# A change to a kernel

A Trainium2 kernel in raw Bass. Each change is traced through the code before it is run; then its result is given, and at the end why.

## The kernel

This version passes the check below. Parts that the changes do not touch are left out, as marked.

~~~python
from contextlib import ExitStack
import concourse.bass as bass
from concourse import mybir
F32 = mybir.dt.float32
BF16 = mybir.dt.bfloat16
I32 = mybir.dt.int32
U32 = mybir.dt.uint32
ALU = mybir.AluOpType
ACT = mybir.ActivationFunctionType
AX = mybir.AxisListType
ds = bass.ds
P = 128
N = 6250
D = 256
DC = D // P
T = -(-N // P)
LAST = N - (T - 1) * P
Q = 4
EPS = 1e-5
GATHERED = 8
FAR = 1.0e30
class Phase:
    def __init__(self, nc, name):
        self.nc, self.name, self.ctx, self.sems = nc, name, ExitStack(), []
    def __enter__(self):
        return self
    def sb(self, name, shape, dt=F32):
        return self.ctx.enter_context(self.nc.sbuf_tensor(f"{self.name}_{name}", shape, dt))
    def ps(self, name, shape, dt=F32):
        return self.ctx.enter_context(self.nc.psum_tensor(f"{self.name}_{name}", shape, dt))
    def sem(self, name):
        s = self.ctx.enter_context(self.nc.semaphore(f"{self.name}_{name}"))
        self.sems.append(s)
        return s
    gathered = []
    def gathered_sem(self, slot):
        self.sems.append(self.gathered[slot])
        return self.gathered[slot]
# ... lines 39 to 50 left out
def steps(eng, n, stages, lead=4, tail=0, unroll=2, in_order=False):
# ... lines 52 to 70 left out
def wait_free(eng, sem, count, q, need=1):
    if not fixed(q) or count >= need:
        eng.wait_ge(sem, count)
def bc(ap, axis, shape):
    return ap.unsqueeze(axis).to_broadcast(shape)
# ... lines 76 to 79 left out
        made = ph.sem("made")
# ... lines 81 to 105 left out
        self.tiles = -(-(self.cols + T) // (2 * Q)) * 2 * Q
        self.quads = self.tiles // Q
# ... lines 108 to 112 left out
    def __init__(self, nc, ph, L, first, n, slots=(0, 1, 2, 3), unroll=4):
        used = [q for q in range(n) if q % unroll in slots]
        assert len(slots) <= 4 and first + len(used) <= L.quads and unroll in (2, 4)
        self.L, self.first, self.n, self.slots, self.unroll = L, first, n, slots, unroll
        self.uses = [len([q for q in used if q % unroll == s]) for s in slots]
        self.rec = ph.sb("moved", [P, len(slots), 5 * Q], I32)
        self.fetched = [ph.sem(f"fetched{k}") for k in range(len(slots))]
        self.stored = [ph.gathered_sem(4 + k) for k in range(len(slots))]
        self.taken = ph.sem("move_taken")
# ... lines 122 to 135 left out
        self.bound = pool.to_reg(P * self.L.tiles - 1)
# ... lines 137 to 149 left out
    def run(self, block, with_sp=True):
        if with_sp:
            @block.sync
            def _(sp):
                steps(sp, self.n, [(0, self.fetch(sp))], unroll=self.unroll)
                self.fetched_all(sp)
        @block.gpsimd
        def _(pool):
            self.start(pool)
            steps(pool, self.n, [(0, self.move(pool))], unroll=self.unroll)
class Carrier:
    def __init__(self, nc, ph, parts):
        self.parts, self.quads = parts, sum(n for _, _, n in parts)
        self.rec = ph.sb("carried", [P, self.quads, 5 * Q], I32)
        self.fetched = ph.sem("records_fetched")
        self.stored = [ph.gathered_sem(4 + k) for k in range(4)]
        self.taken = ph.sem("records_taken")
    def fetch(self, sp):
        at = 0
        for L, first, n in self.parts:
# ... lines 170 to 173 left out
    def landed(self, sp):
        for k in range(4):
            uses = len(range(k, self.quads, 4))
            if uses:
                sp.wait_ge(self.stored[k], 16 * Q * uses)
# ... lines 179 to 191 left out
    def run(self, block, with_sp=True):
        if with_sp:
            @block.sync
            def _(sp):
                self.fetch(sp)
                self.landed(sp)
        @block.gpsimd
        def _(pool):
            self.start(pool)
            self.move(pool, 0, self.quads)
class Unmoved:
    def __init__(self, lists):
        self.lists, self.next = lists, [0] * len(lists)
    def take(self, quads):
        parts = []
        for k, L in enumerate(self.lists):
# ... lines 208 to 213 left out
    def moved(self, L):
        return self.next[self.lists.index(L)] == L.columns
def make_edges(nc, ctx, L, extra=False):
    sb = lambda n, s, dt: ctx.enter_context(nc.sbuf_tensor(f"{L.name}_{n}", s, dt))
    L.src = sb("src", [P, L.tiles], I32)
    L.dst = sb("dst", [P, L.tiles], F32)
    L.extra = sb("extra", [P, L.tiles], F32) if extra else None
    L.block = sb("block", [1, L.tiles], I32)
# ... lines 222 to 224 left out
        loaded = ph.sem("loaded")
        with nc.Block() as block:
            @block.sync
            def _(sp):
                sp.dma_start(rec[:].rearrange("p t k -> p (t k)"),
                             L.dram.rearrange("(p t) k -> p (t k)", p=P)).then_inc(loaded, 16)
                sp.dma_start(L.block[:], L.block_d).then_inc(loaded, 16)
                sp.wait_ge(loaded, 32)
# ... lines 233 to 240 left out
def count_edges(nc, core, L, src_d, dst_d, attr_d=None, watt_d=None, beside=None, clear=None):
    C, K, TE = L.cols, L.chunk, L.tiles
    G = C // K
# ... lines 244 to 248 left out
    with Phase(nc, f"count_{L.name}") as ph:
        carrier = Carrier(nc, ph, beside) if beside else None
        cq = -(-C // Q)
        W = cq * Q
        src = ph.sb("src", [P, W], I32)
        dst = ph.sb("dst", [P, W], I32)
        di = ph.sb("di", [P, W], I32)
        buck = ph.sb("buck", [P, W])
        far = ph.sb("far", [P, W])
# ... lines 258 to 262 left out
        quads = lambda ap: ap.rearrange("p (c j) -> p c j", j=Q)
        FT = TE // 8
        fill = ph.sb("fill", [P, FT, 4], I32)
        NB = 4
        oh = ph.sb("oh", [P, NB, C], BF16)
        at = ph.sb("at", [P, NB, C])
        same = ph.sb("same", [P, 2, G, K])
        groups = ph.sb("groups", [P, T, G + 1])
        before = ph.sb("before", [P, T, G + 1])
        keep = ph.sb("keep", [P, T, G + 1])
        base = ph.sb("base", [P, T])
# ... lines 274 to 284 left out
        block_sb = ph.sb("block", [1, TE], I32)
# ... lines 286 to 308 left out
        with nc.Block() as block:
# ... lines 310 to 347 left out
            def _(dve):
# ... lines 349 to 411 left out
                for k in range(T):
                    if k >= NB:
                        dve.wait_ge(summed, k - NB + 1)
                    dve.scalar_tensor_tensor(out=by_group(at[:, k % NB, :]), in0=by_group(buck[:, 0:C]),
                                             scalar=float(k), in1=bc(before[:, k, 0:G], 2, [P, G, K]),
                                             op0=ALU.is_equal, op1=ALU.mult).then_inc(looked, 1)
# ... lines 418 to 448 left out
            def _(pe):
# ... lines 450 to 453 left out
                for k in range(T):
                    pe.wait_ge(looked, k + 1)
                    for h in range(2):
                        ins = pe.matmul(place[:, h, 0:C // 2], core.ident[:],
                                        at[:, k % NB, h * (C // 2):(h + 1) * (C // 2)],
# ... lines 459 to 466 left out
                ins.then_inc(blksum, 1)
            @block.gpsimd
            def _(pool):
                pool.iota(slot_i[:], pattern=[[1, TE]], base=0, channel_multiplier=0).then_inc(slots, 1)
                if attr_d is not None:
                    pool.wait_ge(attr_in, 16)
                    for q in range(NA):
                        par = q % AB
                        pool.wait_ge(att_sem[par], 16 * parts_in * (q // AB + 1))
                        pool.tensor_tensor(attr[:, par], attr[:, par], bc(w3[:], 1, [P, AC, 64]), ALU.mult
                                           ).then_inc(weighed, 1)
                if carrier:
# ... lines 479 to 493 stand in the diff
        self.mark(ins)
        self.eng.wait_ge(self.sem, self.first + self.k)
def copy_f(dve, out, in_):
    return dve.tensor_scalar(out, in_, 1.0, None, ALU.mult)
def rows_of(table, t, a=0, b=None):
    return table[ds(t * P, P), a:(table.shape[1] if b is None else b)]
def statistics(nc, core, inp, name, beside=None):
    with Phase(nc, name) as ph:
        st = ph.sb("st", [P, T, 6])
        half = ph.sb("half", [P, T])
        mean = ph.sb("mean", [P, T])
# ... lines 505 to 508 left out
        with nc.Block() as block:
# ... lines 510 to 538 left out
            def _(act):
                act.wait_ge(own2, 8)
                act.activation(sq[:], ve[:], ACT.Sqrt).then_inc(sq_ready, 1)
def normalize(nc, core, out, name, add=True, beside=None):
    with Phase(nc, name) as ph:
        z_ready = ph.sem("z_ready")
        carrier = Carrier(nc, ph, beside) if beside else None
        with nc.Block() as block:
# ... lines 547 to 549 left out
            def _(act):
                def scale(t, par):
                    act.activation(out[:, ds(t, 1), :].rearrange("p o d -> p (o d)"),
                                   core.x[:, ds(t, 1), :].rearrange("p o d -> p (o d)"), ACT.Identity,
                                   bias=core.nmean[:, ds(t, 1)], scale=core.rstd[:, ds(t, 1)]).then_inc(z_ready, 1)
                steps(act, T, [(0, scale)])
# ... lines 556 to 567 left out
        got, turned, copied = [ph.sem(n) for n in ("got", "turned", "copied")]
        pieces = []
        for k, (dst, w) in enumerate(parts):
# ... lines 571 to 574 left out
            def _(sp):
                for k, dst, w, r0, n in pieces:
                    sp.dma_start(raw[0:n, k, :], w[r0:r0 + n, :]).then_inc(got, 16)
# ... lines 578 to 596 left out
def project(nc, core, name, inp, nout, w_loads, w_sb=None, bias_loads=(), affine=None, add_to_x=False,
            stores=(), keep_z=None, to_sbuf=(), att=(), att_loads=(), beside=None):
    with Phase(nc, name) as ph:
        carrier = Carrier(nc, ph, beside) if beside else None
        W = w_sb if w_sb is not None else ph.sb("w", [P, DC, nout])
# ... lines 602 to 608 left out
        bias = ph.sb("bias", [P, nout]) if bias_loads else None
# ... lines 610 to 612 left out
        (loaded, z_raw, aff, z_ready, turned, zt_ready, out_done, evac, own_att, sbuf_done, xadd) = [
            ph.sem(n) for n in ("loaded", "z_raw", "affine", "z_ready", "turned", "zt_ready", "out_done", "evac",
                                "own_att", "sbuf_done", "xadd")]
        st = [ph.sem("stored0"), ph.sem("stored1")]
# ... lines 617 to 742 left out
G4 = 4
S8 = 8
def gather_quad(pool, table, ix, rows, sem, bound):
    for j in range(Q):
        pool.indirect_dma_start(rows[:, j, :], None, table, bass.IndirectOffsetOnAxis(ap=ix[:, j:j + 1], axis=0),
                                bounds_check=bound, oob_is_err=False).then_inc(sem, 16)
def blocks_of(nc, engine, L, q, tiles=Q):
    _, vals = nc.values_load_multi_w_load_instructions(L.block[0:1, ds(q * tiles, tiles)], engines=(engine,),
                                                       min_val=0, max_val=T - 1,
                                                       skip_runtime_bounds_check_because="made below T on chip")
    return vals
def edge_max(nc, core, L, name, heads, table, width, val, best, queries=None, extra=None, kept=None,
             beside=None, along=None, s_out=None):
    H, W, dot = heads, width, queries is not None
    R = table.shape[1] if along is not None else W
    with Phase(nc, name) as ph:
        ix = ph.sb("ix", [P, G4, Q], I32)
        rows = ph.sb("rows", [P, G4, Q, R])
        laid = [ph.sem(f"laid{k}") for k in range(G4)] if along is not None else None
        parts = ph.sb("parts", [P, 2, P], BF16)
        rem = ph.sb("rem", [P, 2, Q * H])
        far = ph.sb("far", [P, G4, Q, P], BF16)
        pt = ph.sb("pt", [P, 2, P], BF16)
        sel = ph.sb("sel", [P, Q * H, P], BF16)
        top = ph.sb("top", [P, Q, H])
        ptp = ph.ps("ptp", [P, P], BF16)
        mx = ph.ps("mx", [P, 4, 512])
# ... lines 770 to 774 left out
        got = [ph.gathered_sem(k) for k in range(G4)]
        s4 = ph.sb("s4", [P, S8, Q, P], BF16)
        s_stored = [ph.sem(f"s_stored{k}") for k in range(S8)] if s_out is not None else None
        minus_far = ph.sb("minus_far", [P, 1])
        if dot:
            st = ph.sb("st", [P, 2, Q, P])
            prod = ph.sb("prod", [P, Q, W])
            stp = ph.ps("stp", [P, Q, P], BF16)
# ... lines 783 to 788 left out
                def lay(q, slot):
                    sp.wait_ge(got[slot], (q - slot) * (16 * Q // G4) + 16 * Q)
                    sp.dma_start(along[:, ds(q * Q, Q), :], rows[:, slot, :, W:R]).then_inc(laid[slot], 16)
# ... lines 792 to 830 left out
                def index(q, slot):
                    wait_free(act, got[slot % G4], (q - slot % G4) * (16 * Q // G4), q)
                    act.copy(ix[:, slot % G4, :], L.src[:, ds(q * Q, Q)]).then_inc(ix_ready, 1)
                def copy_st(q, slot):
                    act.wait_ge(st_turned, q + 1)
                    wait_free(act, q_done, q - 1, q)
                    act.copy(st[:, slot % 2], stp[:]).then_inc(st_ready, 1)
                def copy_pt(q, slot):
                    act.wait_ge(pt_turned, q + 1)
                    wait_free(act, mx_done, (q - 1) * Q, q)
                    act.copy(pt[:, slot % 2, :], ptp[:]).then_inc(pt_ready, 1)
                def exclude(q, slot):
                    act.wait_ge(s_ready, q + 1)
                    wait_free(act, mx_done, (q - 3) * Q, q)
                    act.activation(far[:, slot % G4], s4[:, slot], ACT.Identity, bias=minus_far[:],
                                   scale=FAR).then_inc(far_ready, 1)
# ... lines 847 to 866 left out
                def turn_parts(q, slot):
                    pe.wait_ge(parts_own, (q + 1) * 5)
                    wait_free(pe, pt_ready, q, q)
                    pe.transpose(ptp[:], parts[:, slot % 2, :],
                                 core.ident_b[:]).then_inc(pt_turned, 1)
# ... lines 872 to 967 left out
def edge_sum(nc, core, L, name, acc, width, table=None, heads=0, val=None, ma=None, slope=None,
             scale=1.0, along=None, beside=None, fold=False):
    H, W = heads, width
    HA = H * (2 if slope is not None else 1)
    R = W + H
    with Phase(nc, name) as ph:
        ix = ph.sb("ix", [P, G4, Q], I32)
        assert not fold or (H == 1 and along is not None)
        rows = ph.sb("rows", [P, G4, Q, R if fold else W])
        s4 = ph.sb("s4", [P, G4 if H else S8, Q, P])
        one_set = ph.sem("one_set")
        o = ph.ps("o", [P, Q, 512])
        (ix_ready, taken, s_ready, out_done, acc_own, rows_used) = [ph.sem(n) for n in (
            "ix_ready", "taken", "s_ready", "out_done", "acc_own", "rows_used")]
# ... lines 982 to 989 left out
            st = ph.sb("st", [P, 2, Q, P], BF16)
            wr = ph.sb("weighted", [P, 2, Q, H if fold else R])
            me = ph.sb("me", [P, 2, Q, HA])
# ... lines 993 to 995 left out
            stp = ph.ps("stp", [P, 2, 2 * Q, P], BF16)
            mep = ph.ps("mep", [P, 2, 512])
# ... lines 998 to 1003 left out
        with nc.Block() as block:
# ... lines 1005 to 1036 left out
                def index(q, slot):
                    wait_free(act, got[slot % G4], (q - slot % G4) * (16 * Q // G4), q)
                    act.copy(ix[:, slot % G4, :], L.src[:, ds(q * Q, Q)]).then_inc(ix_ready, 1)
                def copy_st(q, slot):
                    act.wait_ge(st_turned, q + 1)
                    wait_free(act, me_done, q - 1, q)
                    act.copy(st[:, slot % 2], stp[:, slot % 2, 0:Q]).then_inc(st_ready, 1)
# ... lines 1044 to 1108 left out
            def _(dve):
                if H:
                    oe = Own(dve, e_own, e_per)
# ... lines 1112 to 1117 left out
                    hi, mid, lo = (ma_parts[:, :, k, :] for k in range(3))
# ... lines 1119 to 1123 left out
                    if fold:
                        dve.memset(rows[:, :, :, W:R], 1.0).then_inc(one_set, 1)
                def onehot(q, slot):
                    if H:
                        wait_free(dve, st_turned, q - 7, q)
                        wait_free(dve, wide_ready, q - 7, q)
                    else:
                        wait_free(dve, out_done, (q - 7) * Q, q)
                    dve.tensor_tensor((s4b if H else s4)[:, slot], bc(core.row[:], 1, [P, Q, P]),
                                      bc(L.dst[:, ds(q * Q, Q)], 2, [P, Q, P]), ALU.is_equal).then_inc(s_ready, 1)
                def exponent(q, slot):
                    if slope is None:
                        yield
                    dve.wait_ge(me_done, q + 1)
                    wait_free(dve, ex_ready, q - 1, q)
                    oe.at(q)
                    eb, mb, v = e[:, slot % 2], me[:, slot % 2], val[:, ds(q * Q, Q), :]
# ... lines 1141 to 1143 left out
                    oe.wait()
                    if slope is None:
                        oe.mark(dve.tensor_tensor(eb, v, mb, ALU.subtract))
                    else:
                        oe.mark(dve.tensor_tensor(eb, v, mb[:, :, H:], ALU.add))
                        yield
                        oe.wait()
# ... lines 1151 to 1153 left out
                        oe.wait()
                        oe.mark(dve.tensor_tensor(eb, eb, mb[:, :, 0:H], ALU.subtract))
                def weigh(q, slot):
                    yield
                    dve.wait_ge(ex_ready, q + 1)
                    dve.wait_ge(got[slot % G4], (q - slot % G4) * (per_quad // G4) + per_quad)
                    src = rows[:, slot % G4]
                    r = wr[:, slot % 2]
                    c = W // H
                    by_head = lambda ap: ap.rearrange("p q (h c) -> p q h c", h=H)
                    dve.tensor_tensor(by_head(r[:, :, 0:W]), by_head(src), bc(r[:, :, W:R], 3, [P, Q, H, c]),
                                      ALU.mult).then_inc(rows_used, 1)
                def add(q, slot):
                    b = blocks_of(nc, mybir.EngineType.DVE, L, q)
                    for j in range(Q):
                        dve.wait_ge(out_done, q * Q + (j + 1))
                        wait_free(dve, acc_own, q * Q + j, q)
                        a = acc[:, ds(b[j], 1), :]
                        dve.tensor_tensor(a, a, o[:, j, 0:R].unsqueeze(1), ALU.add).then_inc(acc_own, 1)
                        yield
                if H:
                    steps(dve, n, [(0, onehot), (2, exponent)] + [(4, weigh)] * (not fold)
# ... lines 1176 to 1181 stand in the diff
        tb = ph.sb("tb", [P, 2, table.shape[1]]) if table is not None else None
        v = ph.sb("v", [P, 2, D])
        den = ph.sb("den", [P, T, 2 * heads]) if heads else None
        has = ph.sb("has", [P, T, 2]) if select else None
        got = [ph.sem("got0"), ph.sem("got1")]
        own, pre = ph.sem("own"), ph.sem("pre")
        per = 1 + 2 * (heads > 0) + 2 * select
        carrier = Carrier(nc, ph, beside) if beside else None
        with nc.Block() as block:
            if carrier:
                carrier.run(block, with_sp=table is None)
            if table is not None:
                @block.sync
                def _(sp):
                    if carrier:
                        carrier.fetch(sp)
                    def load(t, par):
                        wait_free(sp, own, (t - 1) * per, t)
                        sp.dma_start(tb[:, par, :], rows_of(table, t)).then_inc(got[par], 16)
                    steps(sp, T, [(0, load)])
# ... lines 1202 to 1204 left out
            def _(dve):
# ... lines 1206 to 1214 left out
                def tile(t, par):
# ... lines 1216 to 1218 left out
                    if heads:
                        c = W // heads
                        wait_free(dve, own, t * per - per, t)
# ... lines 1222 to 1224 left out
                        dve.wait_ge(got[par], (t - par) * 8 + 16)
                        own_part = tb[:, par, D:2 * D] if select else tb[:, par, 0:D]
# ... lines 1227 to 1235 left out
class Core:
    def __init__(self, nc, ctx):
        sb = lambda n, s, dt=F32: ctx.enter_context(nc.sbuf_tensor(n, s, dt))
# ... lines 1239 to 1242 left out
        self.row = sb("row", [P, P])
        self.part = sb("part", [P, 1])
        self.ident_b = sb("ident_b", [P, P], BF16)
        self.ident4_b = sb("ident4_b", [P, 4, P], BF16)
        Phase.gathered = [ctx.enter_context(nc.semaphore(f"gathered{k}")) for k in range(GATHERED)]
# ... lines 1248 to 1251 left out
        zeroed, got = ph.sem("zeroed"), ph.sem("got")
        with nc.Block() as block:
            @block.vector
            def _(dve):
                dve.memset(core.x[:, T - 1, :], 0.0).then_inc(zeroed, 1)
            @block.sync
            def _(sp):
                sp.dma_start(core.x[:, 0:T - 1, :], x[0:(T - 1) * P, :].rearrange("(t p) d -> p t d", p=P)).then_inc(got, 16)
                sp.wait_ge(zeroed, 1)
                sp.dma_start(core.x[0:LAST, T - 1, :], x[(T - 1) * P:N, :]).then_inc(got, 16)
                sp.wait_ge(got, 32)
# ... lines 1263 to 1267 left out
            def _(sp):
                sp.dma_start(out[0:(T - 1) * P, :].rearrange("(t p) d -> p t d", p=P), core.x[:, 0:T - 1, :]).then_inc(stored, 16)
                sp.dma_start(out[(T - 1) * P:N, :], core.x[0:LAST, T - 1, :]).then_inc(stored, 16)
                sp.wait_ge(stored, 32)
def fill(nc, name, items):
    with Phase(nc, name) as ph:
        with nc.Block() as block:
            @block.vector
            def _(dve):
                for ap, v in items:
                    dve.memset(ap, v)
def layer0_gnn(nc, core, main, unmoved, w):
    pairs = nc.dram_tensor("pairs", [T * P, 2 * D], F32).ap()
    along = nc.dram_tensor("along", [P, main.tiles, D], F32).ap()
    skip = nc.dram_tensor("skip", [T * P, D], F32).ap()
    with ExitStack() as ctx:
        sb = lambda n, s, dt=F32: ctx.enter_context(nc.sbuf_tensor(n, s, dt))
        acc = sb("l0_acc", [P, T, D + 4])
# ... lines 1286 to 1299 left out
        best = sb("l0_best", [P, T, 4])
        score = sb("l0_score", [P, main.tiles, 4])
# ... lines 1302 to 1317 left out
        sb = lambda n, s, dt=F32: ctx.enter_context(nc.sbuf_tensor(f"{name}_{n}", s, dt))
# ... lines 1319 to 1322 left out
def route(nc, core, R, logits, mode, capacity=None, beside=None):
# ... lines 1324 to 1356 left out
                def _(sp):
                    carrier.fetch(sp)
                    carrier.landed(sp)
            @block.gpsimd
            def _(pool):
                pool.iota(run_i[:], pattern=[[1, runs]], base=0, channel_multiplier=0).then_inc(numbered, 1)
                if carrier:
                    carrier.start(pool)
                    carrier.move(pool, 0, carrier.quads)
# ... lines 1366 to 1374 left out
            def _(pe):
                pe.wait_ge(ranked, 1)
                pe.matmul(pre[:], core.tri[:], flat(both[:]), start=True, stop=True)
                pe.matmul(totp[:], core.ones[:], flat(both[:]), start=True, stop=True).then_inc(counted, 1)
# ... lines 1379 to 1465 left out
        rows = ph.sb("rows", [P, G4, D])
        ix = ph.sb("ix", [P, G4, K], I32)
        staged, taken = [ph.sem(n) for n in ("staged", "taken")]
# ... lines 1469 to 1471 left out
            def _(sp):
                for g in range(G4):
                    sp.wait_ge(put[g], 16 * K * len(range(g, T, G4)))
            @block.scalar
            def _(act):
                def stage(t, slot):
                    wait_free(act, put[slot], (t - slot) * (16 * K // G4), t)
                    act.copy(ix[:, slot, :], R.put[:, ds(t, 1), :].rearrange("p o k -> p (o k)"))
                    act.copy(rows[:, slot, :], z[:, ds(t, 1), :].rearrange("p o d -> p (o d)")).then_inc(staged, 1)
                steps(act, T, [(0, stage)], unroll=G4)
# ... lines 1482 to 1493 left out
def experts(nc, core, R, sorted_rows, results, w1, b1, w2, b2, act_fn, beside=None):
# ... lines 1495 to 1630 left out
            def _(act):
                def stage(t, slot):
                    wait_free(act, got[slot], (t - slot) * (16 * K // G4), t)
                    act.copy(ix[:, slot, :], R.take[:, ds(t, 1), :].rearrange("p o k -> p (o k)")).then_inc(staged, 1)
                steps(act, T, [(0, stage)], unroll=G4)
# ... lines 1636 to 1681 left out
def mixture(nc, core, name, logits, mode, k, z, w1, b1, w2, b2, act_fn, capacity=None, beside=(None, None)):
    with ExitStack() as ctx:
        R = Routing(nc, ctx, name, w1.shape[0], k)
# ... lines 1685 to 1720 left out
def layer3_ffn(nc, core, w):
    E = w["w1"].shape[0]
# ... lines 1723 to 1731 left out
def gat_self(nc, core, acc, ma, own_rows):
    H, C = 4, 4
# ... lines 1734 to 1752 left out
            def _(act):
                act.wait_ge(ready, 1)
                act.activation(flat(ex[:]), flat(ex[:]), ACT.Exp).then_inc(done, 1)
def gat_sum(nc, core, L, acc, kept, ma, s_in, slope):
    H, W = 4, 16
    HA, R, B = 2 * H, W + H, 8
# ... lines 1759 to 1780 left out
            def _(sp):
                def load(q, slot):
                    wait_free(sp, out_done, q - 7, q)
                    sp.dma_start(s8[:, slot], s_in[:, ds(q * B, B), :]).then_inc(s_loaded[slot], 16)
                steps(sp, n, [(0, load)], unroll=S8, lead=8)
# ... lines 1786 to 1813 left out
                def copy_st(q, slot):
                    act.wait_ge(st_turned, q + 1)
                    wait_free(act, me_done, q - 1, q)
                    act.copy(st[:, slot % 2], stp[:, slot % 2]).then_inc(st_ready, 1)
                def expo(q, slot):
                    act.wait_ge(e_own, (q + 1) * 4)
                    wait_free(act, parts_own, (q - 1) * 2, q)
                    act.activation(wr[:, slot % 2, :, W:R], e[:, slot % 2], ACT.Exp).then_inc(ex_ready, 1)
# ... lines 1822 to 1894 left out
def gat_scores(nc, core, acc, scores, w):
    H, C = 4, 4
# ... lines 1897 to 1909 left out
            def _(sp):
                for k, a in enumerate((w["b_gat"], w["ln_gamma"], w["ln_beta"])):
                    sp.dma_start(cst[:, k, :], a.rearrange("(o n) -> o n", o=1).to_broadcast([P, F])
                                 ).then_inc(loaded, 16)
# ... lines 1914 to 1945 left out
            def _(act):
                act.wait_ge(own, 13)
                act.activation(root[:], var[:], ACT.Sqrt).then_inc(rooted, 1)
def layer1_ffn(nc, core, gat, unmoved, w):
    HE = 16
    table = nc.dram_tensor("gat_table", [T * P, 4 + HE], F32).ap()
    onehots = nc.dram_tensor("gat_onehots", [P, gat.tiles, P], BF16).ap()
    with ExitStack() as ctx:
# ... lines 1954 to 1956 left out
        ma = sb("gat_ma", [P, T, 8])
        acc = sb("gat_acc", [P, T, HE + 4])
        own_rows = sb("gat_own", [P, T, 4 + HE])
        statistics(nc, core, core.x, "gat_stat", beside=unmoved.take(3))
        with nc.sbuf_tensor("gat_kept", [P, gat.tiles, 4 + HE], F32) as kept:
            project(nc, core, "gat_proj", core.x, HE, [(0, w["W_gat"])],
                    stores=[(table, "out", 0, HE, 4), (table, a_src, 0, 4, 0)],
                    to_sbuf=[(own_rows[:, :, 4:], 0)],
                    att=[(a_src, 0, 4, 4), (ma[:, :, 4:], 0, 4, 4)],
                    att_loads=[(0, w["att_src"].rearrange("(o h) e -> o (h e)", o=1)),
                               (1, w["att_dst"].rearrange("(o h) e -> o (h e)", o=1))],
                    beside=unmoved.take(gat.columns))
            assert unmoved.moved(gat)
            with ExitStack() as c4:
                make_edges(nc, c4, gat)
                load_edges(nc, gat)
                copy_all(nc, "gat_copy", [(ma[:, :, 0:4], a_src[:]), (own_rows[:, :, 0:4], a_src[:])])
                edge_max(nc, core, gat, "gat_max", 4, table, 4 + HE, kept[:, :, 0:4], ma[:, :, 0:4], kept=kept,
                         s_out=onehots)
                gat_self(nc, core, acc, ma, own_rows)
                gat_sum(nc, core, gat, acc, kept, ma, onehots, 0.2)
        gat_scores(nc, core, acc, scores, w)
        with nc.sbuf_tensor("gat_z", [P, T, D], F32) as z:
            normalize(nc, core, z, "gat_norm", add=False)
            mixture(nc, core, "m1", scores, "top", 2, z, w["W1"], w["b1"], w["W2"], w["b2"], ACT.Gelu)
def copy_all(nc, name, pairs):
    with Phase(nc, name) as ph:
        with nc.Block() as block:
            @block.vector
            def _(dve):
# ... lines 1987 to 2013 stand in the diff
    table = nc.dram_tensor("l3_table", [T * P, D + 4], F32).ap()
    left = nc.dram_tensor("l3_left", [T * P, 4], F32).ap()
    with ExitStack() as ctx:
        sb = lambda n, s, dt=F32: ctx.enter_context(nc.sbuf_tensor(n, s, dt))
        al = sb("l3_al", [P, T, H])
        ar = sb("l3_ar", [P, T, H])
        statistics(nc, core, core.x, "l3_stat")
        project(nc, core, "l3_proj", core.x, D, [(0, w["weight"])],
                stores=[(table, "out", 0, D, 0), (left, al, 0, H, 0), (table, ar, 0, H, D)],
                att=[(al, 0, H, C), (ar, 0, H, C)],
                att_loads=[(0, w["attn_l"].rearrange("(o h) e -> o (h e)", o=1)),
                           (1, w["attn_r"].rearrange("(o h) e -> o (h e)", o=1))])
        with Phase(nc, "l3_mix") as ph:
            idx = ph.sb("idx", [P, T, 2], I32)
            ix = ph.sb("ix", [P, G4, 2], I32)
            rows = ph.sb("rows", [P, G4, D + 4])
# ... lines 2030 to 2035 left out
            zeroed, listed, staged, taken, kept, own, ready, done, mix = [ph.sem(n) for n in (
                "zeroed", "listed", "staged", "taken", "kept", "own", "ready", "done", "mix")]
            got = [ph.gathered_sem(k) for k in range(G4)]
            with nc.Block() as block:
# ... lines 2040 to 2049 left out
                def _(act):
                    act.wait_ge(listed, 64)
                    def stage(t, slot):
                        wait_free(act, got[slot], (t - slot) * 8, t)
# ... lines 2054 to 2057 left out
                    act.activation(alpha[:].rearrange("p t h -> p (t h)"), alpha[:].rearrange("p t h -> p (t h)"),
                                   ACT.Exp).then_inc(done, 1)
                @block.gpsimd
                def _(pool):
                    bound = pool.to_reg(N - 1)
                    def gather(t, slot):
                        wait_free(pool, kept, t - 3, t)
                        pool.wait_ge(staged, t + 1)
                        pool.sem_inc(taken, 1)
                        pool.indirect_dma_start(rows[:, slot, :], None, table,
                                                bass.IndirectOffsetOnAxis(ap=ix[:, slot, 0:1], axis=0),
                                                bounds_check=bound, oob_is_err=False).then_inc(got[slot], 16)
                        pool.indirect_dma_start(lrow[:, slot, :], None, left,
                                                bass.IndirectOffsetOnAxis(ap=ix[:, slot, 1:2], axis=0),
                                                bounds_check=bound, oob_is_err=False).then_inc(got[slot], 16)
# ... lines 2073 to 2107 left out
def gnn_stack_kernel(nc, a, out):
    w = [{k[len(p):]: v for k, v in a.items() if k.startswith(p)} for p in LAYERS]
    E = a["src"].shape[0]
# ... lines 2111 to 2156 left out
~~~

## The check

Each version is built for the chip and then run in the instruction-level simulator with its race detector on. The run must end, and the outputs must be finite and agree with the reference within bounds. A version can fail by a data race, a semaphore race, a deadlock, NaN or inf, wrong values, a read of memory that it has not written, or a refusal by the build. The simulator fills memory that was never written with NaN and refuses most reads of bytes that still belong to an earlier tile.

## Change 1, to the kernel above

~~~diff
--- before.py
+++ after.py
@@ -479,15 +479,15 @@
                     carrier.start(pool)
                     carrier.move(pool, 0, carrier.quads)
 class Own:
-    def __init__(self, eng, sem, per, base=0):
-        self.eng, self.sem, self.per, self.base = eng, sem, per, base
+    def __init__(self, eng, sem, per, base=0, most=None):
+        self.eng, self.sem, self.per, self.base, self.most = eng, sem, per, base, most or per
     def at(self, q):
         self.first, self.k = q * self.per + self.base, 0
         return self
     def mark(self, ins):
         self.k += 1
         ins.then_inc(self.sem, 1)
-        assert self.k <= self.per
+        assert self.k <= self.most
     def wait(self):
         self.eng.wait_ge(self.sem, self.first + self.k)
     def then(self, ins):
@@ -1176,6 +1176,275 @@
                           + [(7 if fold else 6, add)], unroll=S8, lead=8)
                 else:
                     steps(dve, n, [(0, onehot), (3, add)], unroll=S8, lead=8)
+def edge_softmax(nc, core, L, name, table, along, acc, val, zd, slope):
+    n, U, CH, W, G = L.quads, 24, 8, D, 3
+    R = W + 1
+    assert n % CH == 0 and U == CH * G
+    with Phase(nc, name) as ph:
+        ix = ph.sb("ix", [P, G4, Q], I32)
+        rows = ph.sb("rows", [P, G4, Q, table.shape[1]])
+        s4 = ph.sb("s4", [P, U, Q, P], BF16)
+        parts = ph.sb("parts", [P, 2, P], BF16)
+        rem = ph.sb("rem", [P, 2, Q])
+        far = ph.sb("far", [P, G4, Q, P], BF16)
+        pt = ph.sb("pt", [P, 2, P], BF16)
+        sel = ph.sb("sel", [P, Q, P], BF16)
+        minus_far = ph.sb("minus_far", [P, 1])
+        top = ph.sb("top", [P, Q])
+        best = ph.sb("best", [P, T, 1])
+        now = ph.sb("now", [P, G, T, 2])
+        now_parts = ph.sb("now_parts", [P, G, T, 3, 2], BF16)
+        now_rest = ph.sb("now_rest", [P, T, 2])
+        drop = ph.sb("drop", [P, G])
+        fade = ph.sb("fade", [P, G])
+        laid_rows = ph.sb("laid_rows", [P, G4, Q, R])
+        st = ph.sb("st", [P, 2, Q, P], BF16)
+        me = ph.sb("me", [P, 2, Q, 2])
+        e = ph.sb("e", [P, 2, Q, 1])
+        ex = ph.sb("ex", [P, 2, Q, 1])
+        ws = ph.sb("ws", [P, G4, Q, P])
+        BK = 3
+        o = ph.ps("o", [P, BK, 512])
+        mx = ph.ps("mx", [P, 2, 512])
+        stp = ph.ps("stp", [P, 2 * Q, P], BF16)
+        ptp = ph.ps("ptp", [P, 8, P], BF16)[:, 0, :]
+        mep = ph.ps("mep", [P, 512])
+        (made, ix_ready, taken, val_ready, parts_own, far_ready, pt_turned, pt_ready, mx_done, top_own, upd_own,
+         s_ready, refreshed, fade_ready, faded, st_turned, st_ready, me_done, e_own, ex_ready, ws_ready, out_done,
+         acc_own, begun) = [ph.sem(k) for k in (
+             "made", "ix_ready", "taken", "val_ready", "parts_own", "far_ready", "pt_turned", "pt_ready", "mx_done",
+             "top_own", "upd_own", "s_ready", "refreshed", "fade_ready", "faded", "st_turned", "st_ready", "me_done",
+             "e_own", "ex_ready", "ws_ready", "out_done", "acc_own", "begun")]
+        got = [ph.gathered_sem(k) for k in range(G4)]
+        laid = [ph.sem(f"laid{k}") for k in range(G4)]
+        loaded = [ph.sem(f"loaded{k}") for k in range(G4)]
+        landed = lambda q, slot: (q - slot % G4) * (16 * Q // G4) + 16 * Q
+        moved = lambda q, slot: (q - slot % G4) * (16 // G4) + 16
+        with nc.Block() as block:
+            @block.sync
+            def _(sp):
+                def lay(q, slot):
+                    sp.wait_ge(got[slot], landed(q, slot))
+                    sp.dma_start(along[:, ds(q * Q, Q), :], rows[:, slot, :, 0:W]).then_inc(laid[slot], 16)
+                def load(q, slot):
+                    sp.wait_ge(laid[slot], moved(q, slot))
+                    wait_free(sp, out_done, (q - 3) * Q, q)
+                    sp.dma_start(laid_rows[:, slot, :, 0:W], along[:, ds(q * Q, Q), :]).then_inc(loaded[slot], 16)
+                steps(sp, n, [(16, load), (3, lay)], unroll=G4, lead=20)
+            @block.gpsimd
+            def _(pool):
+                pool.memset(minus_far[:], -FAR).then_inc(made, 1)
+                pool.memset(sel[:], 0.0).then_inc(made, 1)
+                for k in range(3):
+                    pool.wait_ge(made, k + 2)
+                    pool.affine_select(out=sel[:], in_=sel[:], compare_op=ALU.not_equal, fill=1.0,
+                                       base=-k * Q, pattern=[[-1, Q], [0, P]],
+                                       channel_multiplier=1).then_inc(made, 1)
+                bound = pool.to_reg(N - 1)
+                def gather(q, slot):
+                    wait_free(pool, val_ready, q - (G4 - 1), q)
+                    wait_free(pool, laid[slot], (q - slot) * (16 // G4), q, G4)
+                    pool.wait_ge(ix_ready, q + 1)
+                    pool.sem_inc(taken, 1)
+                    gather_quad(pool, table, ix[:, slot], rows[:, slot], got[slot], bound)
+                steps(pool, n, [(0, gather)], unroll=G4, lead=8)
+            @block.scalar
+            def _(act):
+                def index(q, slot):
+                    wait_free(act, got[slot % G4], (q - slot % G4) * (16 * Q // G4), q)
+                    act.copy(ix[:, slot % G4, :], L.src[:, ds(q * Q, Q)]).then_inc(ix_ready, 1)
+                def exclude(q, slot):
+                    act.wait_ge(s_ready, q + 1)
+                    wait_free(act, mx_done, (q - 3) * Q, q)
+                    act.activation(far[:, slot % G4], s4[:, slot], ACT.Identity, bias=minus_far[:],
+                                   scale=FAR).then_inc(far_ready, 1)
+                def copy_pt(q, slot):
+                    act.wait_ge(pt_turned, q + 1)
+                    wait_free(act, mx_done, (q - 1) * Q, q)
+                    act.copy(pt[:, slot % 2, :], ptp).then_inc(pt_ready, 1)
+                def fading(q, slot):
+                    if slot % CH == CH - 1:
+                        act.wait_ge(refreshed, q + 1)
+                        act.activation(fade[:, slot // CH:slot // CH + 1], drop[:, slot // CH:slot // CH + 1], ACT.Exp
+                                       ).then_inc(fade_ready, CH)
+                def copy_st(q, slot):
+                    act.wait_ge(st_turned, q + 1)
+                    wait_free(act, me_done, q - 1, q)
+                    act.copy(st[:, slot % 2], stp[:, 0:Q]).then_inc(st_ready, 1)
+                def expo(q, slot):
+                    act.wait_ge(e_own, (q + 1) * 4)
+                    wait_free(act, ws_ready, q - 1, q)
+                    act.activation(ex[:, slot % 2], e[:, slot % 2], ACT.Exp).then_inc(ex_ready, 1)
+                def weigh_s(q, slot):
+                    act.wait_ge(ex_ready, q + 1)
+                    wait_free(act, out_done, (q - 3) * Q, q)
+                    for j in range(Q):
+                        ins = act.activation(ws[:, slot % G4, j, :], s4[:, slot, j, :], ACT.Identity,
+                                             scale=ex[:, slot % 2, j, :])
+                    ins.then_inc(ws_ready, 1)
+                act.wait_ge(made, 1)
+                steps(act, n, [(0, index), (3, exclude), (5, copy_pt), (9, fading), (15, copy_st), (18, expo),
+                               (19, weigh_s)], unroll=U, lead=n + U)
+            @block.tensor
+            def _(pe):
+                pe.wait_ge(made, 5)
+                pe.wait_ge(begun, 5)
+                def turn_parts(q, slot):
+                    pe.wait_ge(parts_own, (q + 1) * 5)
+                    wait_free(pe, pt_ready, q, q)
+                    pe.transpose(ptp, parts[:, slot % 2, :], core.ident_b[:]).then_inc(pt_turned, 1)
+                def spread(q, slot):
+                    pe.wait_ge(pt_ready, q + 1)
+                    pe.wait_ge(far_ready, q + 1)
+                    wait_free(pe, top_own, q - 1, q)
+                    for j in range(Q):
+                        out = mx[:, slot % 2, j * P:(j + 1) * P]
+                        pe.matmul(out, far[:, slot % G4, j, :], core.ident_b[:], start=True, stop=False,
+                                  skip_group_check=True)
+                        pe.matmul(out, sel[:, j, :], pt[:, slot % 2, :], start=False, stop=True,
+                                  skip_group_check=True).then_inc(mx_done, 1)
+                def turn_s(q, slot):
+                    pe.wait_ge(s_ready, q + 1)
+                    wait_free(pe, st_ready, q, q)
+                    for j in range(Q):
+                        ins = pe.transpose(stp[:, j, :], s4[:, slot, j, :], core.ident_b[:])
+                    ins.then_inc(st_turned, 1)
+                def maxima(q, slot):
+                    b = blocks_of(nc, mybir.EngineType.PE, L, q)
+                    pe.wait_ge(st_ready, q + 1)
+                    pe.wait_ge(refreshed, q + (CH - slot % CH))
+                    wait_free(pe, e_own, q * 4, q)
+                    for j in range(Q):
+                        ins = pe.matmul(mep[:, j * 6:(j + 1) * 6], st[:, slot % 2, j, :],
+                                        now_parts[:, slot // CH, ds(b[j], 1)].rearrange("p o k h -> p (o k h)"),
+                                        start=True, stop=True)
+                    ins.then_inc(me_done, 1)
+                def collect(q, slot):
+                    pe.wait_ge(loaded[slot % G4], moved(q, slot))
+                    pe.wait_ge(ws_ready, q + 1)
+                    for j in range(Q):
+                        wait_free(pe, acc_own, q * Q + (j - BK + 1), q)
+                        pe.matmul(o[:, (slot * Q + j) % BK, 0:R], ws[:, slot % G4, j, :], laid_rows[:, slot % G4, j, :],
+                                  start=True, stop=True).then_inc(out_done, 1)
+                steps(pe, n, [(20, collect), (16, maxima), (15, turn_s), (5, turn_parts), (6, spread)], unroll=U,
+                      lead=n + U, in_order=True)
+            @block.vector
+            def _(dve):
+                dve.memset(parts[:], 0.0).then_inc(begun, 1)
+                dve.memset(best[:], -FAR).then_inc(begun, 1)
+                dve.memset(now[:, :, :, 0:1], -FAR).then_inc(begun, 1)
+                dve.tensor_copy(now[:, :, :, 1:2], bc(zd, 1, [P, G, T, 1])).then_inc(begun, 1)
+                dve.memset(laid_rows[:, :, :, W:R], 1.0).then_inc(begun, 1)
+                dve.memset(acc[:], 0.0).then_inc(begun, 1)
+                dve.wait_ge(begun, 6)
+                op, oe, orf = Own(dve, parts_own, 5), Own(dve, e_own, 4), Own(dve, refreshed, 1, 1 - CH, CH)
+                def onehot(q, slot):
+                    wait_free(dve, ws_ready, q - (U - 1), q)
+                    dve.tensor_tensor(s4[:, slot], bc(core.row[:], 1, [P, Q, P]),
+                                      bc(L.dst[:, ds(q * Q, Q)], 2, [P, Q, P]), ALU.is_equal).then_inc(s_ready, 1)
+                def score(q, slot):
+                    dve.wait_ge(got[slot % G4], landed(q, slot))
+                    dve.tensor_tensor(val[:, ds(q * Q, Q), :], rows[:, slot % G4, :, W:W + 1],
+                                      L.extra[:, ds(q * Q, Q)].unsqueeze(2), ALU.add).then_inc(val_ready, 1)
+                    yield
+                def split(q, slot):
+                    dve.wait_ge(val_ready, q + 1)
+                    op.at(q)
+                    v = val[:, ds(q * Q, Q), :].rearrange("p q o -> p (q o)")
+                    hi, mid, lo = (parts[:, slot % 2, k * Q:(k + 1) * Q] for k in range(3))
+                    r = rem[:, slot % 2, :]
+                    wait_free(dve, pt_turned, q - 1, q)
+                    op.mark(copy_f(dve, hi, v))
+                    yield
+                    op.wait()
+                    op.mark(dve.tensor_tensor(r, v, hi, ALU.subtract))
+                    yield
+                    op.wait()
+                    op.mark(dve.tensor_copy(mid, r))
+                    yield
+                    op.wait()
+                    op.mark(dve.tensor_tensor(r, r, mid, ALU.subtract))
+                    yield
+                    op.wait()
+                    op.mark(dve.tensor_copy(lo, r))
+                def update(q, slot):
+                    b = blocks_of(nc, mybir.EngineType.DVE, L, q)
+                    wait_free(dve, upd_own, q * Q, q)
+                    dve.wait_ge(mx_done, q * Q + Q)
+                    dve.tensor_reduce(top[:], mx[:, slot % 2, :].rearrange("p (q k) -> p q k", q=Q), AX.X,
+                                      ALU.max).then_inc(top_own, 1)
+                    yield
+                    dve.wait_ge(top_own, q + 1)
+                    for j in range(Q):
+                        wait_free(dve, upd_own, q * Q + j, q)
+                        m = best[:, ds(b[j], 1), :]
+                        dve.tensor_tensor(m, m, top[:, j:j + 1].unsqueeze(1), ALU.max).then_inc(upd_own, 1)
+                        yield
+                def refresh(q, slot):
+                    if slot % CH < CH - 1:
+                        return
+                    g = slot // CH
+                    b = blocks_of(nc, mybir.EngineType.DVE, L, q - (CH - 1))
+                    dve.wait_ge(upd_own, (q + 1) * Q)
+                    wait_free(dve, me_done, q - (U - 1), q)
+                    orf.at(q)
+                    m = now[:, g, :, 0:1]
+                    hi, mid, lo = (now_parts[:, g, :, k, :] for k in range(3))
+                    orf.mark(dve.tensor_tensor(m, best[:], now[:, g, :, 1:2], ALU.add))
+                    yield
+                    orf.wait()
+                    orf.mark(dve.scalar_tensor_tensor(out=m, in0=m, scalar=slope, in1=m, op0=ALU.mult, op1=ALU.max))
+                    yield
+                    orf.wait()
+                    orf.mark(dve.tensor_copy(hi, now[:, g]))
+                    yield
+                    orf.wait()
+                    orf.mark(dve.tensor_tensor(now_rest[:], now[:, g], hi, ALU.subtract))
+                    yield
+                    orf.wait()
+                    orf.mark(dve.tensor_copy(mid, now_rest[:]))
+                    yield
+                    orf.wait()
+                    orf.mark(dve.tensor_tensor(now_rest[:], now_rest[:], mid, ALU.subtract))
+                    yield
+                    orf.wait()
+                    orf.mark(dve.tensor_copy(lo, now_rest[:]))
+                    orf.mark(dve.tensor_tensor(drop[:, g:g + 1].unsqueeze(1), now[:, (g + G - 1) % G, ds(b[0], 1), 0:1],
+                                               now[:, g, ds(b[0], 1), 0:1], ALU.subtract))
+                def exponent(q, slot):
+                    dve.wait_ge(me_done, q + 1)
+                    wait_free(dve, ex_ready, q - 1, q)
+                    oe.at(q)
+                    eb, mb, v = e[:, slot % 2], me[:, slot % 2], val[:, ds(q * Q, Q), :]
+                    oe.mark(dve.tensor_reduce(mb, mep[:, 0:Q * 6].rearrange("p (q k h) -> p q h k", q=Q, k=3),
+                                              AX.X, ALU.add))
+                    yield
+                    oe.wait()
+                    oe.mark(dve.tensor_tensor(eb, v, mb[:, :, 1:2], ALU.add))
+                    yield
+                    oe.wait()
+                    oe.mark(dve.scalar_tensor_tensor(out=eb, in0=eb, scalar=slope, in1=eb, op0=ALU.mult, op1=ALU.max))
+                    yield
+                    oe.wait()
+                    oe.mark(dve.tensor_tensor(eb, eb, mb[:, :, 0:1], ALU.subtract))
+                def add(q, slot):
+                    b = blocks_of(nc, mybir.EngineType.DVE, L, q)
+                    if slot % CH == 0:
+                        g = slot // CH
+                        dve.wait_ge(fade_ready, q + CH)
+                        wait_free(dve, acc_own, q * Q, q)
+                        a = acc[:, ds(b[0], 1), :]
+                        dve.tensor_scalar(a, a, fade[:, g:g + 1], None, ALU.mult).then_inc(faded, CH)
+                        yield
+                    dve.wait_ge(faded, q + (CH - slot % CH))
+                    for j in range(Q):
+                        dve.wait_ge(out_done, q * Q + (j + 1))
+                        wait_free(dve, acc_own, q * Q + j, q)
+                        a = acc[:, ds(b[j], 1), :]
+                        dve.tensor_tensor(a, a, o[:, (slot * Q + j) % BK, 0:R].unsqueeze(1), ALU.add).then_inc(acc_own, 1)
+                        yield
+                steps(dve, n, [(0, onehot), (3, score), (4, split), (7, update), (8, refresh), (16, exponent),
+                               (21, add)], unroll=U, lead=n + U)
 def finish_gnn(nc, core, name, acc, heads, table=None, select=False, beside=None):
     W = D
     with Phase(nc, name) as ph:
@@ -1987,27 +2256,27 @@
                 for dst, src in pairs:
                     dve.tensor_copy(dst, src)
 def layer2_gnn(nc, core, main, w):
-    feats = nc.dram_tensor("l2_feats", [T * P, 4 + D], F32).ap()
+    feats = nc.dram_tensor("l2_feats", [T * P, D + 4], F32).ap()
     along = nc.dram_tensor("l2_along", [P, main.tiles, D], F32).ap()
     own_part = nc.dram_tensor("l2_own", [T * P, 2 * D], F32).ap()
     with ExitStack() as ctx:
         sb = lambda n, s, dt=F32: ctx.enter_context(nc.sbuf_tensor(n, s, dt))
-        wt = sb("l2_w", [P, DC, 2 * D])
-        z_src = sb("l2_zsrc", [P, T, 4])
-        ma = sb("l2_ma", [P, T, 2])
-        score = sb("l2_score", [P, main.tiles, 1])
-        load_transposed(nc, core, [(wt[:, :, 0:D], w["W_self"]), (wt[:, :, D:], w["W_func"])], "l2_turn")
-        statistics(nc, core, core.x, "l2_stat")
-        fill(nc, "l2_fill", [(z_src[:], 0.0), (ma[:], -FAR)])
-        project(nc, core, "l2_proj", core.x, 2 * D, [], w_sb=wt, add_to_x=True,
-                stores=[(feats, "out", D, 2 * D, 4), (own_part, "z", 0, D, 0), (own_part, "out", 0, D, D),
-                        (feats, z_src, 0, 4, 0)],
-                att=[(z_src[:, :, 0:1], D, 1, D), (ma[:, :, 1:2], D, 1, D)],
-                att_loads=[(0, w["W_att"][0:1, 0:D]), (1, w["W_att"][0:1, D:2 * D])])
-        edge_max(nc, core, main, "l2_max", 1, feats, 4, score, ma[:, :, 0:1], extra=main.extra, along=along)
+        zd = sb("l2_zd", [P, T, 1])
         acc = sb("l2_acc", [P, T, D + 1])
-        fill(nc, "l2_fill_acc", [(acc[:], 0.0)])
-        edge_sum(nc, core, main, "l2_sum", acc, D, heads=1, val=score, ma=ma, slope=0.01, along=along, fold=True)
+        with ExitStack() as early:
+            sb = lambda n, s, dt=F32: early.enter_context(nc.sbuf_tensor(n, s, dt))
+            wt = sb("l2_w", [P, DC, 2 * D])
+            z_src = sb("l2_zsrc", [P, T, 4])
+            load_transposed(nc, core, [(wt[:, :, 0:D], w["W_self"]), (wt[:, :, D:], w["W_func"])], "l2_turn")
+            statistics(nc, core, core.x, "l2_stat")
+            fill(nc, "l2_fill", [(z_src[:], 0.0)])
+            project(nc, core, "l2_proj", core.x, 2 * D, [], w_sb=wt, add_to_x=True,
+                    stores=[(feats, "out", D, 2 * D, 0), (own_part, "z", 0, D, 0), (own_part, "out", 0, D, D),
+                            (feats, z_src, 0, 4, D)],
+                    att=[(z_src[:, :, 0:1], D, 1, D), (zd[:], D, 1, D)],
+                    att_loads=[(0, w["W_att"][0:1, 0:D]), (1, w["W_att"][0:1, D:2 * D])])
+        with nc.sbuf_tensor("l2_score", [P, main.tiles, 1], F32) as score:
+            edge_softmax(nc, core, main, "l2_edges", feats, along, acc, score, zd[:], 0.01)
         finish_gnn(nc, core, "l2_finish", acc, 1, table=own_part, select=True)
 def layer3_gnn(nc, core, src_d, dst_d, w):
     H, C = 4, D // 4
~~~

### Trace

1. Hunks in order.
   - `Own` gains `most`, and its assert now reads `self.k <= self.most`.
   - `edge_softmax` is new. It has about twenty SBUF tiles, PSUM tiles `o` (3 banks), `mx`, `stp`, `ptp`, `mep`, 24 named semaphores plus `laid` and `loaded`, and five engine programs run through `steps`.
   - `layer2_gnn` stores features in columns 0 to D and `z_src` in D to D+4. It keeps `zd` and `acc` outside the inner stack, drops `ma` and the `-FAR` fill, and replaces `edge_max`, the fill of `acc` and `edge_sum` by the new function.

2. `Own` with old callers: `most or per` gives `per`, so nothing moves. For `orf` (per 1, base -7, most 8), at q=7 `first` = 0 and the marks are add, stt, hi, rest, mid, rest, lo, drop = 8. `refreshed` ends at 8 = q+1. At q=15 `first` = 8. The counts agree with `fading`'s wait for q+1 and with `maxima`'s q+(8-slot%8).

3. PSUM space: `o` takes 3 banks, `mx` 2, `stp` 8*128*2 = 2048 bytes or 1, `ptp` 1, `mep` 1. That is 8 exactly. Each `collect` output has 257 fp32 columns, inside one bank. `mep` uses 24 columns.

4. SBUF space: `acc` 50372, `core.x` 50176, `s4` 24576, `rows` 16640, `laid_rows` 16448, `ws` 8192, `far` 4096 and small ones. The printed tiles come well below 208 KiB. The length of the edge lists is not printed, so no full total can be formed. `assert n % CH == 0` also depends on `L.quads`; `self.tiles` is a multiple of 8, hence quads a multiple of 2, and the deciding lines are left out.

5. Initial data. `parts`, `best`, `now`, column W of `laid_rows`, and `acc` are written by six DVE instructions, with `dve.wait_ge(begun, 6)`. PE waits for 5, which covers `parts` and `laid_rows`. `minus_far` is mark 1 of `made`, and `sel` is complete at 5. `zd` is written by `project` through `att`. Each first read has its writer.

6. Is the rescaling finite and right? For q=0 the drop is `now[:, 2]` minus `now[:, 0]`, so -1e30 minus either a real value or -1e28. Exp gives 0 and `acc` is 0. Later drops are at most 0. An unseen destination gives equal values and factor 1. Only `b[0]` of a chunk can carry over if tiles are sorted by block; the code making `block` is left out. No NaN shows here.

7. Could `update(q+1)` write `best` before `refresh(q)` reads it, both falling in tick q+8? With generators advanced in turns and refresh ahead of update, refresh's first part reads `best`, update's first part is only the reduce, then the write follows. The body of `steps` is left out; on that reading refresh's `orf.wait()` comes before the write, and no unordered read arises.

8. Reuse of groups: `refresh(31)` waits `me_done` >= 8, covering maxima 0 to 7, the readers of `now_parts[:, 0]`. `fade[0]` is rewritten after `refreshed` >= 32, which DVE issues long after add(0). Closed by those two waits.

9. Gather side: gather(q) waits `val_ready` q-3 and `laid[slot]` (q-slot)*4, so q=4 waits for 16, one lay. load(q) waits for its own lay and for `out_done` (q-3)*4, which is collect(q-4). No cycle among these: lay(q+12) precedes load(q) on SP.

10. Now the `o` ring. `collect` runs `wait_free(pe, acc_own, q * Q + (j - BK + 1), q)` before writing bank `(slot * Q + j) % BK`, with BK = 3 and Q = 4. For q=0 the counts are -2, -1, 0, 1. The fourth matmul returns to bank 0, used by j=0, and the count 1 is not below need=1, so the wait `acc_own >= 1` is issued. For q=1 they are 2, 3, 4, 5. So each quad's last matmul needs the first add of the same quad.

11. Can DVE reach add(0)'s first add while PE stands in collect(0)? DVE's stages are `(16, exponent), (21, add)`: tick 20 has exponent(4), tick 21 add(0). DVE is strict FIFO, by the Trainium skill's TensorE page. exponent(4) begins with `dve.wait_ge(me_done, q + 1)`, that is 5.

12. Who makes `me_done` 5? maxima(4). PE's list is `[(20, collect), (16, maxima), ...]` with `in_order=True`, so tick 20 issues collect(0), then maxima(4). The list is not sorted by offset (5 stands before 6), so its order appears meaningful. collect(0) has no yield and all four matmuls come before maxima(4). The earlier maxima, 0 to 3, in ticks 16 to 19, leave `me_done` at 4.

13. The chain is then: PE at collect(0), j=3, waits `acc_own >= 1`. `acc_own` is raised only in `add`. DVE stands at exponent(4) in tick 20, waiting for `me_done >= 5`. `me_done` is raised only by maxima(4), behind PE's wait. The skill's reorder window moves only LDWEIGHTS, and MATMULs stay in program order, so nothing slips past.

14. Would the opposite order within a PE tick open it? Then maxima(4) passes and DVE goes on to tick 21. There exponent(5) needs maxima(5), in PE tick 21, behind collect(0). add(0) has slot%8 == 0, so its first part is the fade and the yield. Its j=0 add lies in the second part, behind exponent(5)'s first part if generators take turns. The cycle closes again. Only an order finishing all of add(0) before exponent(5) would escape, together with maxima ahead of collect.

15. Are the earlier needs met so that the stall is reached? collect(0) needs `loaded` 16, where load(0) has only laid(0) before it, and `ws_ready` 1. weigh_s(0) is ACT tick 19, after expo(0), which needs exponent(0) from DVE tick 16. All are served before tick 20.

16. Remaining places. `weigh_s` waits `out_done` (q-3)*4 for the four slots of `ws`, which is right. `stp` single buffer: turn_s waits `st_ready` q. `mep`: maxima waits `e_own` q*4, which covers the reduce of q-1. `feats` columns W to W+1 feed `score`, matching the store at D.

17. Weighing. The cycle between `acc_own` and `me_done` occurs at the first quad on any timing, under the printed stage lists. The unseen `steps` body and the quad-count assert are the residual doubt. No earlier race was found. The forecast is a hang: the run stops with PE in the fourth matmul wait of collect(0) and DVE in exponent(4).

Verdict before the run: it deadlocks (chance of passing: 14 in 100).

### Result

The version deadlocked.

~~~text
DeadlockException: Deadlock detected!
simulate(): machine quiescent with 9 timeline(s) still parked — deadlock:
  Core 0: DVE waits for PE, PE waits for DVE.
  The program has branches, so an instruction said to be still to come may never run.
  Core 0: DVE is stuck at I-51481 (EventSemaphore, just before kernel.py:1419): l2_edges_me_done (Sem198) is 4 and must be >= 5. PE I-35483 (Matmult, kernel.py:1318) would add 1, but comes 10 instructions after I-35443, where PE is stuck; 203 more instructions would add to it.
  Core 0: PE is stuck at I-35443 (Matmult, kernel.py:1327): l2_edges_acc_own (Sem190) is 0 and must be >= 1. DVE I-51579 (TensorTensor, kernel.py:1444) would add 1, but comes 37 instructions after I-51481, where DVE is stuck; 831 more instructions would add to it.
  Core 0: PL is stuck at I-30811 (EventSemaphore, just before kernel.py:747): l2_edges_ix_ready (Sem184) is 20 and must be >= 21. ACT I-31023 (TensorCopy, kernel.py:1255) would add 1, but comes 6 instructions after I-31014, where ACT is stuck; 187 more instructions would add to it.
  Core 0: SP is stuck at I-80885 (FusedRegOps, just before kernel.py:1232): l2_edges_out_done (Sem189) is 3 and must be >= 4. PE I-35443 (Matmult, kernel.py:1327) would add 1, but PE is stuck at it; 828 more instructions would add to it.
  Core 0: ACT is stuck at I-31014 (EventSemaphore, just before kernel.py:1273): l2_edges_st_turned (Sem196) is 5 and must be >= 6. PE I-35489 (Matmult, kernel.py:1310) would add 1, but comes 15 instructions after I-35443, where PE is stuck; 202 more instructions would add to it.
~~~

## Trying a fix

Steps 10 to 13 found it. PE at I-35443, `collect(0)`'s fourth matmul, has `acc_own` 0 and needs 1; DVE at I-51481, `exponent(4)`, has `me_done` 4 and needs 5. The repair must order `maxima(5)` before `collect(0)`, since step 14 shows that swapping within tick 20 is insufficient.

~~~diff
--- before.py
+++ after.py
@@ -1327,5 +1327,5 @@
                         pe.matmul(o[:, (slot * Q + j) % BK, 0:R], ws[:, slot % G4, j, :], laid_rows[:, slot % G4, j, :],
                                   start=True, stop=True).then_inc(out_done, 1)
-                steps(pe, n, [(20, collect), (16, maxima), (15, turn_s), (5, turn_parts), (6, spread)], unroll=U,
+                steps(pe, n, [(16, maxima), (15, turn_s), (5, turn_parts), (6, spread), (21, collect)], unroll=U,
                       lead=n + U, in_order=True)
             @block.vector
~~~

At tick t, PE now issues `maxima(t-16)` before `collect(t-21)`, so DVE can pass that tick's `exponent` and reach its first add. `weigh_s` and `load` still wait only for a collect two ticks or more behind `weigh_s`, or one ahead of `load`, which does not hold up the needed gathers. Counts and space stay as they were. The left-out `steps`, block order, and faults in rescaling hidden so far are the main risks. Chance of passing: 77 in 100.

The patched version passed the check.

The check confirms that the wait cycle is gone; the patched version was not run on a chip. The patch cures the fault, keeps the three-bank ring and adds one tick of lag between `weigh_s` and `collect`. "The repair must order `maxima(5)` before `collect(0)`" is too strong: issuing the j=0 add ahead of `exponent(5)`, with `maxima(4)` ahead of `collect(0)`, would also break this cycle. To end the deadlock, that add would also have to come ahead of `split(17)` and `update(14)` in DVE's tick 21, or `turn_parts(15)` and `spread(14)`, for which they wait, ahead of `collect(0)` in PE's tick 20. The patch puts both of these ahead of `collect(0)`. In the forecast, "wait only for a collect" holds for `out_done` alone: `weigh_s` also waits for `ex_ready`, and `load` for `laid`.

## Why change 1 failed

A ring smaller than one stage's trip makes that stage wait for its own consumer, so whatever the consumer's engine waits for first and the stage's own engine supplies has to be issued ahead of the instruction that waits. This follows from the code's wait counts and issue order. Before the change, `edge_sum` declared `o` with `Q` banks, one for each matmul of a quad. A chip would hang too: the Trainium skill's TensorE page states that MATMULs stay in program order, that LDWEIGHTS alone is pulled ahead, and that the Vector queue is strict FIFO.

The trace in hindsight. The forecast was right, and by the true cause. Steps 10 to 13 decided it. Step 14 is false in "Only an order finishing all of add(0) before exponent(5) would escape": its own wait, `acc_own` >= 1, needs the j=0 add and not the other three, and the patched version escapes without finishing add(0) first, by moving `collect` to a later tick behind `maxima`. It also leaves out that `split(17)` and `update(14)`, in DVE's tick 21, wait for `turn_parts(15)` and `spread(14)`, which stand behind `collect(0)` in PE's tick 20. Its swap within tick 20 was not run. Steps 7, 12 and 14 rested on the left-out `steps` body; the message confirms the order for step 12. The result also settles step 4's doubt: the build got past `n % CH == 0` and the space limit. Step 15's "load(0) has only laid(0) before it" is true only of the lay whose semaphore it waits on: as step 9 says, lay(12) and the lays before it also stand ahead of load(0) on SP. They were served, since collect(0) did reach its fourth matmul.

To carry over. When a PSUM ring has fewer banks than one stage writes per trip, find the consumer that must free a bank mid-stage, and check on both engines that no other wait of the same or an earlier tick closes a cycle between them, including where each `yield` splits the consumer.
